# A change to a kernel

A Trainium2 kernel in raw Bass. Each change is traced through the code before it is run; then its result is given, and at the end why.

## The inputs

From the reference program:

~~~python
kernel_name = 'mk_conv_seq_d2_conv_nchw256_r4_748b8f'
~~~

The reference program's inputs, by name, type and shape:

~~~text
x: float32 [4, 64, 32, 32]
L0_conv_W_value: float32 [64, 64]
L0_conv_b_value: float32 [64]
L0_conv_W_off: float32 [64, 64]
L0_conv_b_off: float32 [64]
L0_conv_W_attn: float32 [64, 32]
L0_conv_b_attn: float32 [32]
L0_conv_W_out: float32 [64, 64]
L0_conv_b_out: float32 [64]
L1_conv_move0_bias: float32 [1, 64, 1, 1]
L1_conv_conv_w: float32 [64, 64, 3, 3]
L1_conv_bn_gamma: float32 [64]
L1_conv_bn_beta: float32 [64]
L1_conv_move1_bias: float32 [1, 64, 1, 1]
L1_conv_prelu_a: float32 [64]
L1_conv_move2_bias: float32 [1, 64, 1, 1]
~~~

## The kernel

This version passes the check below.

~~~python
from contextlib import ExitStack
import numpy as np
import concourse.bass as bass
from concourse import mybir
F32 = mybir.dt.float32
BF16 = mybir.dt.bfloat16
I32 = mybir.dt.int32
ALU = mybir.AluOpType
ACT = mybir.ActivationFunctionType
AX = mybir.AxisListType
B, C, H, W = 4, 64, 32, 32
HEADS, POINTS = 8, 4
HD = C // HEADS
HP = HEADS * POINTS
NQ = H * W
PAIR = 2
G = B // PAIR
P = PAIR * C
YH = 2
RH = H // YH
HALF = RH * W
NCH = HALF // P
TAPS = 4
NT = TAPS * TAPS
TAP0 = -2
VECTOR_LINES = (2, 3)
GPSIMD_ROWS = (0, 1, 2)
GPSIMD_PAIRS = (0, 1)
VP = H + TAPS
HW = W // 2
SEG = HW + TAPS - 1
CP = W + 2
K = 3
BN_EPS = 1e-5
p_bv, p_bo, p_move0, p_gamma, p_beta, p_move1, p_prelu, p_move2 = range(8)
p_off = 8
p_att = p_off + 2
NPRM = p_att + HP
def constants():
    j = np.arange(W)
    second = (j >= W // 2).astype(np.float64)
    pos = np.linspace(0.0, 1.0, W) * W - 0.5 - j - second
    sel = np.zeros((P, G, P), np.float32)
    for g in range(G):
        for i in range(PAIR):
            for h in range(HEADS):
                row = g * C + i * HP + h * POINTS
                sel[row:row + POINTS, g, i * C + h * HD:i * C + (h + 1) * HD] = 1.0
    eye = np.eye(C)
    avg = np.block([[eye, eye], [eye, eye]]) * 0.5
    diff = np.block([[eye, -eye], [-eye, eye]]) * 0.5
    rows = [pos, j + second, -j, [-(TAP0 + k) for k in range(TAPS)], [0.5, -1.5]]
    rows = np.tile(np.concatenate(rows)[None], (P, 1))
    return np.concatenate([rows, sel.reshape(P, G * P), np.eye(P), avg, diff], 1).astype(np.float32)
c_pos, c_abs, c_neg = 0, W, 2 * W
c_tap = 3 * W
c_mid = c_tap + TAPS
c_sel = c_mid + 2
c_eye = c_sel + G * P
c_avg = c_eye + P
c_dif = c_avg + P
NCONST = c_dif + P
def deformable_attention_then_binary_conv(nc, x, const, w_in, w_out, params, w_conv, w_abs, out):
    ctx = ExitStack()
    with ctx:
        def sb(name, shape, dt=F32):
            return ctx.enter_context(nc.sbuf_tensor(name, shape, dt))
        def sem(name):
            return ctx.enter_context(nc.semaphore(name))
        xs = sb("xs", [P, G, NQ])
        cst = sb("cst", [P, NCONST])
        win = sb("win", [P, 3 * PAIR * HP + P])
        wp = win[:, 0:3 * PAIR * HP].rearrange("p (k n) -> p k n", k=3)
        wv = win[:, 3 * PAIR * HP:]
        wo = sb("wo", [P, P])
        ones = sb("ones", [P, P])
        top_ones = sb("top_ones", [P, P])
        prm = sb("prm", [P, NPRM])
        wcf = sb("wcf", [P, K * K * C])
        wab = sb("wab", [P, K * K * C])
        wcb = sb("wcb", [P, K * K, P], BF16)
        vpad = sb("vpad", [P, G, VP, 2, SEG])
        u = sb("u", [P, 2, YH, HALF])
        tab = sb("tab", [P, 3, HALF])
        hat = sb("hat", [P, 2, 2 * TAPS, HALF])
        ay = sb("ay", [P, 2, TAPS, HALF])
        lsub = sb("lsub", [P, YH, HALF])
        ex = sb("ex", [P, YH, HALF])
        prob = sb("prob", [P, YH, HALF])
        lmax = sb("lmax", [P, YH, HALF // POINTS])
        lsum = sb("lsum", [P, YH, HALF // POINTS])
        lrec = sb("lrec", [P, YH, HALF // POINTS])
        a = sb("a", [P, TAPS, HALF])
        PR = 8
        prod = sb("prod", [P, PR, G, HALF])
        sum2 = sb("sum2", [P, 2, 2, G, HALF])
        sum4 = sb("sum4", [P, 2, G, HALF])
        sum8 = sb("sum8", [P, G, HALF])
        over = sb("over", [P, 2 * YH])
        overt = sb("overt", [P, 2, HALF])
        overs = sb("overs", [P, 2, HALF])
        flag = sb("flag", [1, 2])
        flagi = sb("flagi", [1, 1], I32)
        x1 = sb("x1", [P, G, NQ])
        sg = sb("sg", [P, G, CP, CP], BF16)
        wabs = sb("wabs", [P, K * K * C])
        bns = sb("bns", [P, G * YH, 6])
        mv = sb("mv", [P, 2])
        st = sb("st", [P, 16])
        spare = prod[:].rearrange("p r g n -> p (r g n)")
        def share(i, n, of=spare):
            return of[:, i * NQ:(i + n) * NQ]
        zz, zr, zq, res = (share(2 * i, 2).rearrange("p (g n) -> p g n", g=G) for i in range(4))
        gxy = share(0, 2).rearrange("p (d n) -> p d n", d=2)
        gt = share(2, 2).rearrange("p (d n) -> p d n", d=2)
        gatt, gay, ga = share(4, 1), share(5, 1), share(6, 1)
        gacc = share(0, 2, sum2[:].rearrange("p m j g n -> p (m j g n)")).rearrange("p (g n) -> p g n", g=G)
        banks = [ctx.enter_context(nc.psum_tensor(f"banks{i}", [P, G, HALF], F32)) for i in range(4)]
        bank = [banks[i // 2][:, i % 2, :] for i in range(8)]
        ps_out = [[bank[0], bank[1]], [bank[2], bank[3]]]
        ps_w = [banks[2], banks[3]]
        ps_y = [[bank[0], bank[1]], [bank[6], bank[7]]]
        ps_v = [[bank[0], bank[1]], [bank[7], bank[3]]]
        ps_off = [[bank[4], bank[5]], [bank[0], bank[1]]]
        ps_log = [bank[6], bank[3]]
        ps_att = [bank[2], bank[3]]
        ps_flag = bank[2]
        s_x = [sem(f"x_in{yh}") for yh in range(YH)]
        s_cst = sem("const_in")
        s_win = sem("weights_in")
        s_prm = sem("params_in")
        s_late = sem("late_weights_in")
        s_zero = sem("memsets_done")
        s_first = sem("first_row_set")
        s_off = sem("offsets_ready")
        s_log = sem("logits_ready")
        s_v = sem("values_ready")
        s_vp = sem("upper_values_stored")
        s_vlow = sem("lower_values_stored")
        s_u = sem("positions_ready")
        s_abs = sem("abs_ready")
        s_hat = sem("hats_ready")
        s_exp = sem("exp_ready")
        s_max = sem("max_ready")
        s_sub = sem("sub_ready")
        s_sum = sem("sums_ready")
        s_rec = sem("recips_ready")
        s_prob = sem("probs_ready")
        s_att = sem("probs_turned")
        s_ay = sem("ay_ready")
        s_a = sem("tap_weights_ready")
        s_ap = sem("last_tap_weights_ready")
        s_w = sem("spread_ready")
        s_p = sem("products_ready")
        s_s2 = sem("pair_sums_ready")
        s_s4 = sem("row_sums_ready")
        s_s8 = sem("two_rows_sums_ready")
        s_o = sem("projected")
        s_ov1 = sem("over_abs")
        s_ov = sem("over_ready")
        s_last = sem("last_pair_sums_ready")
        s_seven = sem("row_6_and_pair_ready")
        s_fps = sem("flag_summed")
        s_f1 = sem("flag_steps")
        s_flag = sem("flag_ready")
        s_x1 = sem("x1_ready")
        s_sg = sem("signs_ready")
        s_wc = sem("conv_weights_ready")
        s_wab = sem("abs_weights_ready")
        s_pre = sem("bn_constants")
        s_y = sem("conv_ready")
        s_bns = sem("bn_stats_done")
        s_mv = sem("bn_aggregated")
        s_pair = sem("bn_paired")
        s_st = sem("bn_steps")
        s_sd = sem("bn_root")
        s_k = sem("bn_scale_ready")
        s_z = sem("z_ready")
        s_r = sem("relu_ready")
        s_q = sem("line_ready")
        s_l = sem("vector_line_ready")
        s_res = sem("result_ready")
        s_done = sem("stored")
        s_ga = sem("g_weights_ready")
        s_gw = sem("g_spread_ready")
        s_gt = sem("g_probs_turned")
        s_gd = sem("g_steps")
        s_gc = sem("g_accumulated")
        s_go = sem("g_projected")
        s_gx = sem("g_x1_ready")
        s_gs = sem("g_signs_ready")
        def chunk(t, g, yh):
            return t[:, g, yh * HALF:(yh + 1) * HALF]
        def rows(ap):
            return ap.rearrange("p (y x) -> p y x", x=W)
        def along(ap, d):
            n = ap.shape[1]
            return ap.unsqueeze(1).to_broadcast([P, RH, n]) if d == 0 else ap.unsqueeze(2).to_broadcast([P, n, W])
        def sel_of(g):
            return cst[:, c_sel + g * P:c_sel + (g + 1) * P]
        def v_window(g, yh, ky, kx):
            y0 = yh * RH + ky + yh
            return vpad[:, g, y0:y0 + RH, :, kx:kx + HW].rearrange("p g y a x -> p g (y a) x")
        def values_of(g, yh):
            y0 = yh * RH - TAP0
            r = vpad[:, g, y0:y0 + RH, 0, -TAP0:]
            return bass.AP(r.tensor, r.offset, [r.ap[0], [2 * SEG, RH], [SEG + TAP0, 2], [1, HW + 1]])
        def both_halves(ap):
            r = rows(ap)
            return bass.AP(r.tensor, r.offset, [r.ap[0], [W, RH], [HW - 1, 2], [1, HW + 1]])
        def by_half_row(ap):
            return ap.rearrange("p g (n x) -> p g n x", x=HW)
        def is_gpsimds(t):
            return t % TAPS == TAPS - 1 and t // TAPS in GPSIMD_ROWS
        def weights_done(t):
            return sum(is_gpsimds(n) == is_gpsimds(t) for n in range(t + 1))
        def products_done(t, g):
            n = NT * YH - 2
            return t + 1 if t < n else n + 2 * (t - n) + g + 1
        block = ctx.enter_context(nc.Block())
        @block.sync
        def _(sp):
            for yh in range(YH):
                for g in range(G):
                    src = x[PAIR * g:PAIR * (g + 1)].rearrange("b c h w -> (b c) (h w)")
                    sp.dma_start(chunk(xs, g, yh), src[:, yh * HALF:(yh + 1) * HALF]).then_inc(s_x[yh], 16)
                if yh == 0:
                    sp.dma_start(cst[:], const).then_inc(s_cst, 16)
            sp.dma_start(wo[:], w_out).then_inc(s_late, 16)
            sp.dma_start(wcf[:], w_conv).then_inc(s_late, 16)
            sp.dma_start(wab[:], w_abs).then_inc(s_late, 16)
            n = 0
            for yh in range(YH):
                for g in range(G):
                    n += 1
                    sp.wait_ge(s_res, n)
                    dst = out[PAIR * g:PAIR * (g + 1)].rearrange("b c h w -> (b c) (h w)")
                    sp.dma_start(dst[:, yh * HALF:(yh + 1) * HALF], chunk(res, g, yh)).then_inc(s_done, 16)
            sp.wait_ge(s_done, 16 * G * YH)
        @block.tensor
        def _(pe):
            def offsets(yh):
                for d in range(2):
                    for g in range(G):
                        mm = pe.matmul(ps_off[yh][d][g * C:(g + 1) * C, :], wp[:, d, :], chunk(xs, g, yh), start=True, stop=True)
                    mm.then_inc(s_off, 1)
            def logits_bias(yh):
                pe.matmul(ps_log[yh][:], top_ones[:], prm[:, p_att:p_att + HP].unsqueeze(1).to_broadcast([P, HALF // HP, HP]),
                          start=True, stop=False, skip_group_check=True)
            def logits(yh):
                for n in range(NCH):
                    for g in range(G):
                        at = n * P + g * C
                        q = yh * HALF + n * P
                        mm = pe.matmul(ps_log[yh][:, at:at + C], xs[:, g, q:q + P], wp[:, 2, :], start=False,
                                       stop=(n == NCH - 1 and g == G - 1), skip_group_check=True)
                mm.then_inc(s_log, 1)
            def values(yh):
                for g in range(G):
                    pe.matmul(ps_v[yh][g][:], wv, chunk(xs, g, yh), start=True, stop=True).then_inc(s_v, 1)
            def turn(yh):
                pe.wait_ge(s_prob, yh + 1)
                for n in range(NCH):
                    mm = pe.transpose(ps_att[yh][:, n * P:(n + 1) * P], prob[:, yh, n * P:(n + 1) * P], cst[:, c_eye:c_eye + P])
                mm.then_inc(s_att, 1)
            def spread(t):
                pe.wait_ge(s_ap if is_gpsimds(t) else s_a, weights_done(t))
                if t >= 2:
                    pe.wait_ge(s_p, products_done(t - 2, G - 1))
                for g in range(G):
                    pe.matmul(ps_w[t % 2][:, g, :], sel_of(g), a[:, t % TAPS, :], start=True, stop=True).then_inc(s_w, 1)
            def project_two_rows(j):
                yh = j // 2
                pe.wait_ge(s_s8, j + 1)
                if j == 0:
                    pe.wait_ge(s_late, 48)
                    pe.wait_ge(s_u, 4)
                if j == 2:
                    pe.wait_ge(s_ay, 2 * TAPS)
                    pe.wait_ge(s_f1, 1)
                for g in range(G):
                    mm = pe.matmul(ps_out[yh][g][:], wo[:], sum8[:, g, :], start=(j != 1), stop=(j == 1))
                mm.then_inc(s_o, 1)
            def project_last(j):
                for g in range(G):
                    if j == 0:
                        pe.wait_ge(s_seven, g + 1)
                        pe.matmul(ps_out[1][g][:], wo[:], sum4[:, 1, g, :], start=False, stop=False)
                    else:
                        pe.wait_ge(s_last, G + g + 1)
                        pe.matmul(ps_out[1][g][:], wo[:], sum2[:, 1, 1, g, :], start=False, stop=True).then_inc(s_o, 1)
            def convolve_row(yh, g, ky, first_row, last_row):
                for kx in range(K):
                    y0 = yh * RH + first_row + ky
                    mm = pe.matmul(ps_y[yh][g][:, first_row * W:last_row * W], wcb[:, ky * K + kx, :],
                                   sg[:, g, y0:y0 + last_row - first_row, kx:kx + W], start=(ky == 0 and kx == 0),
                                   stop=(ky == K - 1 and kx == K - 1 and last_row == RH), skip_group_check=True)
                return mm
            def convolve_above(g, ky):
                convolve_row(0, g, ky, 0, RH if ky < K - 1 else RH - 1)
            def convolve_rest(g):
                convolve_row(0, g, 2, RH - 1, RH).then_inc(s_y, 1)
                for ky in range(K):
                    mm = convolve_row(1, g, ky, 0, RH)
                mm.then_inc(s_y, 1)
            pe.wait_ge(s_zero, 1)
            for n in range(2):
                pe.matmul(bank[5][:], ones[:], ones[:].unsqueeze(1).to_broadcast([P, HALF // P, P]), start=True, stop=True)
            pe.wait_ge(s_first, 2)
            pe.wait_ge(s_prm, 16)
            logits_bias(0)
            pe.wait_ge(s_win, 16)
            pe.wait_ge(s_x[0], 32)
            logits(0)
            offsets(0)
            pe.wait_ge(s_x[1], 32)
            values(0)
            pe.wait_ge(s_cst, 16)
            turn(0)
            values(1)
            for t in range(NT * YH):
                if t == 0:
                    pe.wait_ge(s_u, 2)
                if t == 1:
                    pe.wait_ge(s_sub, 1)
                    pe.wait_ge(s_vlow, 2)
                spread(t)
                if t == 2:
                    logits_bias(1)
                    logits(1)
                if t == 3:
                    pe.wait_ge(s_vp, 2)
                    offsets(1)
                if t == 11:
                    turn(1)
                if t == 14:
                    pe.wait_ge(s_ov, 4)
                    pe.wait_ge(s_ay, TAPS)
                    pe.matmul(ps_flag[0:1, 0:4], ones[:, 0:1], over[:], start=True, stop=True).then_inc(s_fps, 1)
                if t in (18, 25, 30):
                    project_two_rows((18, 25, 30).index(t))
                if t == 29:
                    pe.wait_ge(s_wc, 2)
                    pe.wait_ge(s_sg, 2)
                    for ky in range(K):
                        convolve_above(0, ky)
            project_last(0)
            convolve_above(1, 0)
            project_last(1)
            convolve_above(1, 1)
            convolve_above(1, 2)
            pe.wait_ge(s_flag, 1)
            beyond = pe.value_load(flagi[0:1, 0:1], min_val=0, max_val=1)
            with pe.If(beyond > 0):
                pe.wait_ge(s_x1, 4)
                for n in range(2 * NCH):
                    mm = pe.transpose(bank[n // NCH][:, (n % NCH) * P:(n % NCH + 1) * P],
                                      prob[:, n // NCH, (n % NCH) * P:(n % NCH + 1) * P], cst[:, c_eye:c_eye + P])
                mm.then_inc(s_gt, 1)
                with pe.Fori(0, NQ) as key:
                    pe.wait_ge(s_ga, key + 1)
                    for g in range(G):
                        for yh in range(YH):
                            mm = pe.matmul(bank[4 + 2 * yh + g][:], sel_of(g), ga[:, yh * HALF:(yh + 1) * HALF],
                                           start=True, stop=True)
                    mm.then_inc(s_gw, 1)
                pe.wait_ge(s_gc, 1)
                for yh in range(YH):
                    for g in range(G):
                        mm = pe.matmul(ps_out[yh][g][:], wo[:], chunk(gacc, g, yh), start=True, stop=True)
                mm.then_inc(s_go, 1)
                pe.wait_ge(s_gs, 4)
                for g in range(G):
                    for ky in range(K):
                        convolve_above(g, ky)
            pe.end_ifs()
            pe.wait_ge(s_p, products_done(NT * YH - 1, G - 1))
            for g in range(G):
                pe.wait_ge(s_sg, 3 + g)
                convolve_rest(g)
            pe.wait_ge(s_mv, 1)
            pe.matmul(bank[4][:, 0:2], cst[:, c_avg:c_avg + P], mv[:, 0:2], start=True, stop=True)
            pe.matmul(bank[4][:, 2:3], cst[:, c_dif:c_dif + P], mv[:, 0:1], start=True, stop=True,
                      skip_group_check=True).then_inc(s_pair, 1)
        @block.scalar
        def _(act):
            act.dma_start(prm[:], params).then_inc(s_prm, 16)
            act.dma_start(win[:], w_in).then_inc(s_win, 16)
            order = [(0, 0, 0), (0, 1, 0), (0, 0, 1), (0, 0, 2), (0, 0, 3), (0, 1, 1), (0, 1, 2), (0, 1, 3)]
            order += [(1, d, k) for d in range(2) for k in range(TAPS)]
            def distance(n):
                yh, d, k = order[n]
                act.wait_ge(s_u, 2 * yh + d + 1)
                if n >= 3:
                    act.wait_ge(s_hat, n - 2)
                nc.scalar.activation(tab[:, n % 3, :], u[:, d, yh, :], ACT.Abs, bias=cst[:, c_tap + k:c_tap + k + 1]).then_inc(s_abs, 1)
            def hats(first, last):
                distance(first)
                for n in range(first, last):
                    if n + 1 < last:
                        distance(n + 1)
                    yh, d, k = order[n]
                    act.wait_ge(s_abs, n + 1)
                    nc.scalar.activation(hat[:, yh, d * TAPS + k, :], tab[:, n % 3, :], ACT.Relu, bias=1.0, scale=-1.0).then_inc(s_hat, 1)
            act.wait_ge(s_sub, 1)
            nc.scalar.activation(ex[:, 0, :], lsub[:, 0, :], ACT.Exp).then_inc(s_exp, 1)
            act.wait_ge(s_cst, 16)
            hats(0, 1)
            hats(1, 2)
            act.wait_ge(s_prm, 16)
            act.wait_ge(s_zero, 2)
            for g in range(G):
                act.wait_ge(s_v, g + 1)
                nc.scalar.activation(values_of(g, 0), both_halves(ps_v[0][g][:]), ACT.Identity,
                                     bias=prm[:, p_bv:p_bv + 1]).then_inc(s_vp, 1)
            hats(2, 8)
            act.wait_ge(s_sub, 2)
            nc.scalar.activation(ex[:, 1, :], lsub[:, 1, :], ACT.Exp).then_inc(s_exp, 1)
            hats(8, 16)
            for n in range(2 * YH):
                yh, d = divmod(n, 2)
                if n >= 2:
                    act.wait_ge(s_ov, n - 1)
                nc.scalar.activation(overt[:, n % 2, :], u[:, d, yh, :], ACT.Abs, bias=cst[:, c_mid:c_mid + 1]).then_inc(s_ov1, 1)
                act.wait_ge(s_ov1, n + 1)
                nc.scalar.activation(overs[:, n % 2, :], overt[:, n % 2, :], ACT.Relu, bias=cst[:, c_mid + 1:c_mid + 2],
                                     accum_out=over[:, n:n + 1]).then_inc(s_ov, 1)
            act.wait_ge(s_late, 48)
            act.wait_ge(s_zero, 3)
            for i in range(PAIR):
                at = slice(i * C, (i + 1) * C)
                nc.scalar.activation(wcb[at, :, at], wcf[at, :].rearrange("p (k c) -> p k c", k=K * K), ACT.Sign).then_inc(s_wc, 1)
            nc.scalar.activation(wabs[:], wab[:], ACT.Abs, accum_out=st[:, 0:1]).then_inc(s_wab, 1)
            act.wait_ge(s_wab, 1)
            nc.scalar.activation(st[:, 1:2], st[:, 0:1], ACT.Identity, scale=1.0 / (K * K * C)).then_inc(s_pre, 1)
            nc.scalar.activation(st[:, 4:5], prm[:, p_beta:p_beta + 1], ACT.Identity, bias=prm[:, p_move1:p_move1 + 1]).then_inc(s_pre, 1)
            nc.scalar.activation(st[:, 5:6], prm[:, p_prelu:p_prelu + 1], ACT.Identity, scale=-1.0, bias=1.0).then_inc(s_pre, 1)
            act.wait_ge(s_pre, 1)
            nc.scalar.activation(st[:, 2:3], st[:, 1:2], ACT.Identity, scale=st[:, 1:2]).then_inc(s_pre, 1)
            nc.scalar.activation(st[:, 3:4], prm[:, p_gamma:p_gamma + 1], ACT.Identity, scale=st[:, 1:2]).then_inc(s_pre, 1)
            act.wait_ge(s_zero, 4)
            def signs(wait_on, done):
                for n in range(G * YH):
                    yh, g = divmod(n, G)
                    act.wait_ge(wait_on, n + 1)
                    nc.scalar.activation(sg[:, g, 1 + yh * RH:1 + (yh + 1) * RH, 1:1 + W], rows(chunk(x1, g, yh)), ACT.Sign,
                                         bias=prm[:, p_move0:p_move0 + 1]).then_inc(done, 1)
            signs(s_x1, s_sg)
            act.wait_ge(s_flag, 1)
            beyond = act.value_load(flagi[0:1, 0:1], min_val=0, max_val=1)
            with act.If(beyond > 0):
                signs(s_gx, s_gs)
            act.end_ifs()
            nc.scalar.activation(st[:, 14:15], ones[:, 0:1], ACT.Sqrt)
            act.wait_ge(s_st, 3)
            nc.scalar.activation(st[:, 8:9], st[:, 7:8], ACT.Sqrt).then_inc(s_sd, 1)
            act.wait_ge(s_k, 3)
            for n in range(G * YH):
                yh, g = divmod(n, G)
                act.wait_ge(s_z, n + 1)
                nc.scalar.activation(chunk(zr, g, yh), chunk(zz, g, yh), ACT.Relu, bias=st[:, 12:13]).then_inc(s_r, 1)
                if n not in VECTOR_LINES:
                    nc.scalar.activation(chunk(zq, g, yh), chunk(zz, g, yh), ACT.Identity, bias=st[:, 13:14],
                                         scale=prm[:, p_prelu:p_prelu + 1]).then_inc(s_q, 1)
        @block.gpsimd
        def _(pool):
            pool.memset(ones[:], 1.0).then_inc(s_zero, 1)
            pool.memset(vpad[:].rearrange("p g y a x -> p (g y a x)"), 0.0).then_inc(s_zero, 1)
            pool.memset(wcb[:].rearrange("p k c -> p (k c)"), 0.0).then_inc(s_zero, 1)
            pool.memset(sg[:].rearrange("p g y x -> p (g y x)"), 0.0).then_inc(s_zero, 1)
            def last_weight(m):
                if m not in GPSIMD_ROWS:
                    return
                yh, ky = divmod(m, TAPS)
                pool.wait_ge(s_ay, m + 1)
                pool.wait_ge(s_hat, 5 if yh == 0 else 12)
                if m >= 1:
                    pool.wait_ge(s_w, 2 * TAPS * m)
                pool.tensor_tensor(a[:, TAPS - 1, :], ay[:, yh, ky, :], hat[:, yh, TAPS - 1, :], ALU.mult).then_inc(s_ap, 1)
            last_weight(0)
            for m in range(TAPS * YH - 1):
                for j in range(2):
                    t = TAPS * m + 2 * j
                    pool.wait_ge(s_p, products_done(t + 1, G - 1))
                    if m >= 2:
                        pool.wait_ge(s_s4, m - 1)
                    pool.tensor_tensor(sum2[:, m % 2, j], prod[:, t % PR], prod[:, (t + 1) % PR], ALU.add).then_inc(s_s2, 1)
                last_weight(m + 1)
                pool.wait_ge(s_s2, 2 * m + 2)
                if m >= 2:
                    pool.wait_ge(s_s8, m // 2)
                pool.tensor_tensor(sum4[:, m % 2], sum2[:, m % 2, 0], sum2[:, m % 2, 1], ALU.add).then_inc(s_s4, 1)
                if m % 2 and m // 2 in GPSIMD_PAIRS:
                    if m > 1:
                        pool.wait_ge(s_o, m // 2)
                    pool.wait_ge(s_s4, m + 1)
                    pool.tensor_tensor(sum8[:], sum4[:, 0], sum4[:, 1], ALU.add).then_inc(s_s8, 1)
        @block.vector
        def _(dve):
            def positions(yh, d):
                dve.wait_ge(s_off, 2 * yh + d + 1)
                at = cst[:, c_pos:c_pos + W] if d == 0 else cst[:, c_pos + yh * RH:c_pos + (yh + 1) * RH]
                nc.vector.scalar_tensor_tensor(out=rows(u[:, d, yh, :]), in0=rows(ps_off[yh][d][:]),
                                               scalar=prm[:, p_off + d:p_off + d + 1], in1=along(at, d), op0=ALU.add,
                                               op1=ALU.add).then_inc(s_u, 1)
            def grouped(ap):
                return ap.rearrange("p (n k) -> p n k", k=POINTS)
            def spread_points(ap):
                return ap.unsqueeze(2).to_broadcast([P, HALF // POINTS, POINTS])
            def softmax_head(yh):
                dve.wait_ge(s_log, yh + 1)
                nc.vector.tensor_reduce(lmax[:, yh, :], grouped(ps_log[yh][:]), AX.X, ALU.max).then_inc(s_max, 1)
                dve.wait_ge(s_max, yh + 1)
                nc.vector.tensor_tensor(grouped(lsub[:, yh, :]), grouped(ps_log[yh][:]), spread_points(lmax[:, yh, :]),
                                        ALU.subtract).then_inc(s_sub, 1)
            def softmax_sum(yh):
                dve.wait_ge(s_exp, yh + 1)
                nc.vector.tensor_reduce(lsum[:, yh, :], grouped(ex[:, yh, :]), AX.X, ALU.add).then_inc(s_sum, 1)
            def softmax_recip(yh):
                dve.wait_ge(s_sum, yh + 1)
                nc.vector.reciprocal(lrec[:, yh, :], lsum[:, yh, :]).then_inc(s_rec, 1)
            def softmax_scale(yh):
                dve.wait_ge(s_rec, yh + 1)
                nc.vector.tensor_tensor(grouped(prob[:, yh, :]), grouped(ex[:, yh, :]), spread_points(lrec[:, yh, :]),
                                        ALU.mult).then_inc(s_prob, 1)
            def store_lower_values():
                dve.wait_ge(s_zero, 2)
                for g in range(G):
                    dve.wait_ge(s_v, G + g + 1)
                    nc.vector.tensor_scalar(values_of(g, 1), both_halves(ps_v[1][g][:]), prm[:, p_bv:p_bv + 1], None,
                                            ALU.add).then_inc(s_vlow, 1)
            def attend(yh, ky):
                dve.wait_ge(s_att, yh + 1)
                dve.wait_ge(s_hat, (2 if ky == 0 else 5 + ky) if yh == 0 else 13 + ky)
                nc.vector.tensor_tensor(ay[:, yh, ky, :], ps_att[yh][:], hat[:, yh, TAPS + ky, :], ALU.mult).then_inc(s_ay, 1)
            def weight(t):
                if is_gpsimds(t):
                    return
                yh, k = divmod(t, NT)
                ky, kx = divmod(k, TAPS)
                dve.wait_ge(s_ay, yh * TAPS + ky + 1)
                dve.wait_ge(s_hat, (1 if kx == 0 else 2 + kx) if yh == 0 else 9 + kx)
                if t >= TAPS:
                    dve.wait_ge(s_w, 2 * (t - TAPS + 1))
                nc.vector.tensor_tensor(a[:, t % TAPS, :], ay[:, yh, ky, :], hat[:, yh, kx, :], ALU.mult).then_inc(s_a, 1)
            def product(t):
                yh, k = divmod(t, NT)
                ky, kx = divmod(k, TAPS)
                if t == 0:
                    dve.wait_ge(s_vp, 2)
                    dve.wait_ge(s_vlow, 2)
                if t >= PR:
                    dve.wait_ge(s_s2, (t - PR) // 2 + 1)
                both = slice(0, G)
                for g in ([both] if t < NT * YH - 2 else [slice(g, g + 1) for g in range(G)]):
                    dve.wait_ge(s_w, 2 * t + g.stop)
                    nc.vector.tensor_tensor(by_half_row(prod[:, t % PR, g, :]), by_half_row(ps_w[t % 2][:, g, :]),
                                            v_window(g, yh, ky, kx), ALU.mult).then_inc(s_p, 1)
            def residual_of(yh, g, done):
                nc.vector.scalar_tensor_tensor(out=chunk(x1, g, yh), in0=ps_out[yh][g][:], scalar=prm[:, p_bo:p_bo + 1],
                                               in1=chunk(xs, g, yh), op0=ALU.add, op1=ALU.add).then_inc(done, 1)
            def residual(yh, done):
                for g in range(G):
                    residual_of(yh, g, done)
            def two_rows(j):
                dve.wait_ge(s_s4, 2 * j + 2)
                if j:
                    dve.wait_ge(s_o, j)
                nc.vector.tensor_tensor(sum8[:], sum4[:, 0], sum4[:, 1], ALU.add).then_inc(s_s8, 1)
            def last_pair(j):
                m = TAPS * YH - 1
                dve.wait_ge(s_s4, m - 1)
                for g in range(G):
                    t = TAPS * m + 2 * j
                    dve.wait_ge(s_p, products_done(t + 1, g))
                    nc.vector.tensor_tensor(sum2[:, 1, j, g, :], prod[:, t % PR, g, :], prod[:, (t + 1) % PR, g, :],
                                            ALU.add).then_inc(s_last, 1)
            def row_6_and_pair():
                dve.wait_ge(s_s4, TAPS * YH - 1)
                for g in range(G):
                    dve.wait_ge(s_last, g + 1)
                    nc.vector.tensor_tensor(sum4[:, 1, g, :], sum4[:, 0, g, :], sum2[:, 1, 0, g, :], ALU.add).then_inc(s_seven, 1)
            nc.vector.memset(top_ones[:], 0.0).then_inc(s_first, 1)
            dve.wait_ge(s_first, 1)
            nc.vector.memset(top_ones[0:1, :], 1.0).then_inc(s_first, 1)
            softmax_head(0)
            dve.wait_ge(s_cst, 16)
            dve.wait_ge(s_prm, 16)
            positions(0, 0)
            softmax_sum(0)
            softmax_recip(0)
            positions(0, 1)
            softmax_scale(0)
            attend(0, 0)
            weight(0)
            store_lower_values()
            weight(1)
            for t in range(NT * YH):
                if t % TAPS == 2 and t + 2 < NT * YH:
                    attend(*divmod((t + 2) // TAPS, TAPS))
                if t == 3:
                    softmax_head(1)
                if t == 4:
                    positions(1, 0)
                    positions(1, 1)
                if t == 6:
                    softmax_sum(1)
                if t == 7:
                    softmax_recip(1)
                if t == 8:
                    softmax_scale(1)
                if t == 17:
                    dve.wait_ge(s_fps, 1)
                    nc.vector.reduce_sum(flag[:, 0:1], ps_flag[0:1, 0:4], AX.X).then_inc(s_f1, 1)
                if t == 19:
                    dve.wait_ge(s_f1, 1)
                    nc.vector.tensor_scalar(flagi[:], flag[:, 0:1], 0.0, None, ALU.is_gt).then_inc(s_flag, 1)
                if t + 2 < NT * YH:
                    weight(t + 2)
                product(t)
                if t == 27:
                    dve.wait_ge(s_o, 2)
                    residual(0, s_x1)
                if t in (12, 20, 28) and (t - 12) // 8 not in GPSIMD_PAIRS:
                    two_rows((t - 12) // 8)
                if t == NT * YH - 2:
                    last_pair(0)
                    row_6_and_pair()
            last_pair(1)
            for g in range(G):
                dve.wait_ge(s_o, 4 + g)
                residual_of(1, g, s_x1)
            beyond = dve.value_load(flagi[0:1, 0:1], min_val=0, max_val=1)
            with dve.If(beyond > 0):
                dve.wait_ge(s_gt, 1)
                for yh in range(YH):
                    nc.vector.tensor_copy(gatt[:, yh * HALF:(yh + 1) * HALF], bank[yh][:]).then_inc(s_gd, 1)
                    for d in range(2):
                        at = cst[:, c_abs:c_abs + W] if d == 0 else cst[:, c_abs + yh * RH:c_abs + (yh + 1) * RH]
                        nc.vector.tensor_tensor(rows(gxy[:, d, yh * HALF:(yh + 1) * HALF]), rows(u[:, d, yh, :]), along(at, d),
                                                ALU.add).then_inc(s_gd, 1)
                nc.vector.memset(gacc[:].rearrange("p g n -> p (g n)"), 0.0).then_inc(s_gd, 1)
                def general_hat(axis, key, times, into, base, done):
                    dve.wait_ge(s_gd, base)
                    nc.vector.tensor_scalar(gt[:, 0, :], gxy[:, axis, :], cst[:, bass.ds(c_neg + key, 1)], 1.0, ALU.add,
                                            ALU.add).then_inc(s_gd, 1)
                    dve.wait_ge(s_gd, base + 1)
                    nc.vector.tensor_scalar(gt[:, 1, :], gt[:, 0, :], -1.0, 2.0, ALU.mult, ALU.add).then_inc(s_gd, 1)
                    dve.wait_ge(s_gd, base + 2)
                    nc.vector.tensor_tensor(gt[:, 0, :], gt[:, 0, :], gt[:, 1, :], ALU.min).then_inc(s_gd, 1)
                    dve.wait_ge(s_gd, base + 3)
                    nc.vector.scalar_tensor_tensor(out=into, in0=gt[:, 0, :], scalar=0.0, in1=times, op0=ALU.max,
                                                   op1=ALU.mult).then_inc(done, 1)
                SETUP, PER_Y, PER_X = 7, 4, 3 + G * YH
                with dve.Fori(0, H) as key_y:
                    at_y = SETUP + key_y * (PER_Y + PER_X * W)
                    general_hat(1, key_y, gatt, gay, at_y, s_gd)
                    for half in range(2):
                        with dve.Fori(0, HW) as key_x:
                            at_x = at_y + PER_Y + PER_X * HW * half + PER_X * key_x
                            general_hat(0, half * HW + key_x, gay, ga, at_x, s_ga)
                            dve.wait_ge(s_gw, W * key_y + half * HW + 1 + key_x)
                            for g in range(G):
                                first = (2 * -TAP0) * SEG + -TAP0 + half * (SEG - 1)
                                value = vpad[:, g].rearrange("p y a x -> p (y a x)")[
                                    :, bass.ds(key_y * (2 * SEG) + key_x + first, 1)]
                                for yh in range(YH):
                                    nc.vector.scalar_tensor_tensor(out=chunk(gacc, g, yh), in0=bank[4 + 2 * yh + g][:], scalar=value,
                                                                   in1=chunk(gacc, g, yh), op0=ALU.mult,
                                                                   op1=ALU.add).then_inc(s_gd, 1)
                dve.wait_ge(s_gd, SETUP + H * (PER_Y + PER_X * W))
                dve.sem_inc(s_gc, 1)
                dve.wait_ge(s_go, 1)
                dve.wait_ge(s_sg, 4)
                for yh in range(YH):
                    residual(yh, s_gx)
            dve.end_ifs()
            for n in range(G * YH):
                g, yh = divmod(n, YH)
                dve.wait_ge(s_y, n + 1)
                nc.vector.bn_stats(bns[:, n, :], ps_y[yh][g][:]).then_inc(s_bns, 1)
            dve.wait_ge(s_bns, G * YH)
            nc.vector.bn_aggr(mv[:], bns[:].rearrange("p n s -> p (n s)")).then_inc(s_mv, 1)
            dve.wait_ge(s_pair, 1)
            nc.vector.tensor_copy(st[:, 9:12], bank[4][:, 0:3]).then_inc(s_st, 1)
            dve.wait_ge(s_st, 1)
            dve.wait_ge(s_pre, 5)
            nc.vector.scalar_tensor_tensor(out=st[:, 6:7], in0=st[:, 11:12], scalar=st[:, 11:12], in1=st[:, 10:11], op0=ALU.mult,
                                           op1=ALU.add).then_inc(s_st, 1)
            dve.wait_ge(s_st, 2)
            nc.vector.tensor_scalar(st[:, 7:8], st[:, 6:7], st[:, 2:3], BN_EPS, ALU.mult, ALU.add).then_inc(s_st, 1)
            dve.wait_ge(s_sd, 1)
            nc.vector.reciprocal(st[:, 6:7], st[:, 8:9]).then_inc(s_st, 1)
            dve.wait_ge(s_st, 4)
            nc.vector.scalar_tensor_tensor(out=st[:, 8:9], in0=st[:, 6:7], scalar=st[:, 6:7], in1=st[:, 7:8], op0=ALU.mult,
                                           op1=ALU.mult).then_inc(s_st, 1)
            dve.wait_ge(s_st, 5)
            nc.vector.tensor_scalar(st[:, 11:12], st[:, 8:9], -0.5, 1.5, ALU.mult, ALU.add).then_inc(s_st, 1)
            dve.wait_ge(s_st, 6)
            nc.vector.scalar_tensor_tensor(out=st[:, 10:11], in0=st[:, 11:12], scalar=st[:, 6:7], in1=st[:, 3:4], op0=ALU.mult,
                                           op1=ALU.mult).then_inc(s_k, 1)
            dve.wait_ge(s_k, 1)
            nc.vector.scalar_tensor_tensor(out=st[:, 12:13], in0=st[:, 9:10], scalar=st[:, 10:11], in1=st[:, 4:5], op0=ALU.mult,
                                           op1=ALU.subtract, reverse1=True).then_inc(s_k, 1)
            dve.wait_ge(s_k, 2)
            nc.vector.tensor_scalar(st[:, 13:14], st[:, 12:13], prm[:, p_prelu:p_prelu + 1], prm[:, p_move2:p_move2 + 1], ALU.mult, ALU.add).then_inc(s_k, 1)
            def scaled(n):
                yh, g = divmod(n, G)
                nc.vector.scalar_tensor_tensor(out=chunk(zz, g, yh), in0=ps_y[yh][g][:], scalar=st[:, 10:11], in1=chunk(x1, g, yh),
                                               op0=ALU.mult, op1=ALU.add).then_inc(s_z, 1)
            def line(n):
                yh, g = divmod(n, G)
                dve.wait_ge(s_z, n + 1)
                nc.vector.tensor_scalar(chunk(zq, g, yh), chunk(zz, g, yh), prm[:, p_prelu:p_prelu + 1], st[:, 13:14], ALU.mult,
                                        ALU.add).then_inc(s_l, 1)
            def prelu(n):
                yh, g = divmod(n, G)
                dve.wait_ge(s_r, n + 1)
                if n in VECTOR_LINES:
                    dve.wait_ge(s_l, VECTOR_LINES.index(n) + 1)
                else:
                    dve.wait_ge(s_q, n + 1)
                nc.vector.scalar_tensor_tensor(out=chunk(res, g, yh), in0=chunk(zr, g, yh), scalar=st[:, 5:6], in1=chunk(zq, g, yh),
                                               op0=ALU.mult, op1=ALU.add).then_inc(s_res, 1)
            scaled(0)
            scaled(1)
            scaled(2)
            scaled(3)
            prelu(0)
            line(2)
            prelu(1)
            line(3)
            prelu(2)
            prelu(3)
def kernel(**inputs):
    import concourse.bacc as _bacc
    from concourse.bass_utils import run_bass_kernel_spmd as _run
    def get(name):
        return np.ascontiguousarray(inputs[name])
    def blocks(w):
        out = np.zeros((P, w.shape[1] * PAIR), w.dtype)
        for i in range(PAIR):
            out[i * w.shape[0]:(i + 1) * w.shape[0], i * w.shape[1]:(i + 1) * w.shape[1]] = w
        return out
    w_off = get("L0_conv_W_off").reshape(C, HP, 2)
    w_proj = np.stack([blocks(w_off[:, :, 0]), blocks(w_off[:, :, 1]), blocks(get("L0_conv_W_attn"))], 1)
    conv_w = get("L1_conv_conv_w")
    params = [get(n).reshape(C) for n in ("L0_conv_b_value", "L0_conv_b_out", "L1_conv_move0_bias", "L1_conv_bn_gamma",
                                          "L1_conv_bn_beta", "L1_conv_move1_bias", "L1_conv_prelu_a", "L1_conv_move2_bias")]
    arrays = {
        "x": get("x"),
        "const": constants(),
        "w_in": np.concatenate([w_proj.reshape(P, -1), blocks(get("L0_conv_W_value"))], 1),
        "w_out": blocks(get("L0_conv_W_out")),
        "params": np.concatenate([np.tile(np.stack(params, 1), (PAIR, 1)), np.tile(get("L0_conv_b_off").reshape(HP, 2), (B, 1)),
                                  np.tile(get("L0_conv_b_attn").reshape(1, HP), (P, 1))], 1),
        "w_conv": np.tile(conv_w.transpose(1, 2, 3, 0).reshape(C, K * K * C), (PAIR, 1)),
        "w_abs": np.tile(conv_w.reshape(C, C * K * K), (PAIR, 1)),
    }
    arrays = {n + "_dram": np.ascontiguousarray(v) for n, v in arrays.items()}
    nc = _bacc.Bacc("TRN2", target_bir_lowering=False, num_devices=1)
    args = [nc.dram_tensor(n, v.shape, F32, kind="ExternalInput").ap() for n, v in arrays.items()]
    args.append(nc.dram_tensor("out_dram", (B, C, H, W), F32, kind="ExternalOutput").ap())
    deformable_attention_then_binary_conv(nc, *args)
    r = _run(nc, [arrays], core_ids=[0])
    return r.results[0]["out_dram"]
~~~

## The check

Each version is built for the chip and then run in the instruction-level simulator with its race detector on. The run must end, and the outputs must be finite and agree with the reference within bounds. A version can fail by a data race, a semaphore race, a deadlock, NaN or inf, wrong values, a read of memory that it has not written, or a refusal by the build. The simulator fills memory that was never written with NaN and refuses most reads of bytes that still belong to an earlier tile.

## Change 1, to the kernel above

~~~diff
--- before.py
+++ after.py
@@ -90,7 +90,7 @@
         lmax = sb("lmax", [P, YH, HALF // POINTS])
         lsum = sb("lsum", [P, YH, HALF // POINTS])
         lrec = sb("lrec", [P, YH, HALF // POINTS])
-        a = sb("a", [P, TAPS, HALF])
+        a = sb("a", [P, 2, TAPS, HALF])
         PR = 8
         prod = sb("prod", [P, PR, G, HALF])
         sum2 = sb("sum2", [P, 2, 2, G, HALF])
@@ -213,7 +213,10 @@
         def is_gpsimds(t):
             return t % TAPS == TAPS - 1 and t // TAPS in GPSIMD_ROWS
         def weights_done(t):
-            return sum(is_gpsimds(n) == is_gpsimds(t) for n in range(t + 1))
+            row = t // TAPS
+            if is_gpsimds(t):
+                return sum(m in GPSIMD_ROWS for m in range(row + 1))
+            return t + 1 if row == 0 else TAPS - (0 in GPSIMD_ROWS) + row
         def products_done(t, g):
             n = NT * YH - 2
             return t + 1 if t < n else n + 2 * (t - n) + g + 1
@@ -268,7 +271,7 @@
                 if t >= 2:
                     pe.wait_ge(s_p, products_done(t - 2, G - 1))
                 for g in range(G):
-                    pe.matmul(ps_w[t % 2][:, g, :], sel_of(g), a[:, t % TAPS, :], start=True, stop=True).then_inc(s_w, 1)
+                    pe.matmul(ps_w[t % 2][:, g, :], sel_of(g), a[:, t // TAPS % 2, t % TAPS, :], start=True, stop=True).then_inc(s_w, 1)
             def project_two_rows(j):
                 yh = j // 2
                 pe.wait_ge(s_s8, j + 1)
@@ -331,7 +334,7 @@
                 if t == 3:
                     pe.wait_ge(s_vp, 2)
                     offsets(1)
-                if t == 11:
+                if t == 10:
                     turn(1)
                 if t == 14:
                     pe.wait_ge(s_ov, 4)
@@ -474,9 +477,9 @@
                 yh, ky = divmod(m, TAPS)
                 pool.wait_ge(s_ay, m + 1)
                 pool.wait_ge(s_hat, 5 if yh == 0 else 12)
-                if m >= 1:
-                    pool.wait_ge(s_w, 2 * TAPS * m)
-                pool.tensor_tensor(a[:, TAPS - 1, :], ay[:, yh, ky, :], hat[:, yh, TAPS - 1, :], ALU.mult).then_inc(s_ap, 1)
+                if m >= 2:
+                    pool.wait_ge(s_w, 2 * TAPS * (m - 1))
+                pool.tensor_tensor(a[:, m % 2, TAPS - 1, :], ay[:, yh, ky, :], hat[:, yh, TAPS - 1, :], ALU.mult).then_inc(s_ap, 1)
             last_weight(0)
             for m in range(TAPS * YH - 1):
                 for j in range(2):
@@ -534,15 +537,18 @@
                 dve.wait_ge(s_hat, (2 if ky == 0 else 5 + ky) if yh == 0 else 13 + ky)
                 nc.vector.tensor_tensor(ay[:, yh, ky, :], ps_att[yh][:], hat[:, yh, TAPS + ky, :], ALU.mult).then_inc(s_ay, 1)
             def weight(t):
-                if is_gpsimds(t):
-                    return
-                yh, k = divmod(t, NT)
-                ky, kx = divmod(k, TAPS)
-                dve.wait_ge(s_ay, yh * TAPS + ky + 1)
-                dve.wait_ge(s_hat, (1 if kx == 0 else 2 + kx) if yh == 0 else 9 + kx)
-                if t >= TAPS:
-                    dve.wait_ge(s_w, 2 * (t - TAPS + 1))
-                nc.vector.tensor_tensor(a[:, t % TAPS, :], ay[:, yh, ky, :], hat[:, yh, kx, :], ALU.mult).then_inc(s_a, 1)
+                dve.wait_ge(s_ay, 1)
+                dve.wait_ge(s_hat, 1 if t == 0 else 2 + t)
+                nc.vector.tensor_tensor(a[:, 0, t, :], ay[:, 0, 0, :], hat[:, 0, t, :], ALU.mult).then_inc(s_a, 1)
+            def weights(m):
+                yh, ky = divmod(m, TAPS)
+                n = TAPS - (m in GPSIMD_ROWS)
+                dve.wait_ge(s_ay, m + 1)
+                dve.wait_ge(s_hat, 1 + n if yh == 0 else 8 + n)
+                if m >= 2:
+                    dve.wait_ge(s_w, 2 * TAPS * (m - 1))
+                nc.vector.tensor_tensor(a[:, m % 2, 0:n, :], ay[:, yh, ky, :].unsqueeze(1).to_broadcast([P, n, HALF]),
+                                        hat[:, yh, 0:n, :], ALU.mult).then_inc(s_a, 1)
             def product(t):
                 yh, k = divmod(t, NT)
                 ky, kx = divmod(k, TAPS)
@@ -596,8 +602,9 @@
             store_lower_values()
             weight(1)
             for t in range(NT * YH):
-                if t % TAPS == 2 and t + 2 < NT * YH:
-                    attend(*divmod((t + 2) // TAPS, TAPS))
+                m = t // TAPS + 1
+                if t % TAPS == 1 and m < TAPS * YH:
+                    attend(*divmod(m, TAPS))
                 if t == 3:
                     softmax_head(1)
                 if t == 4:
@@ -615,8 +622,10 @@
                 if t == 19:
                     dve.wait_ge(s_f1, 1)
                     nc.vector.tensor_scalar(flagi[:], flag[:, 0:1], 0.0, None, ALU.is_gt).then_inc(s_flag, 1)
-                if t + 2 < NT * YH:
-                    weight(t + 2)
+                if t == 0:
+                    weight(2)
+                if t % TAPS == C and m < TAPS * YH:
+                    weights(m)
                 product(t)
                 if t == 27:
                     dve.wait_ge(s_o, 2)
~~~

### Trace

1. The diff, hunk by hunk.
- `a` grows from `[P, TAPS, HALF]` to `[P, 2, TAPS, HALF]`: 8192 more bytes per partition.
- `weights_done` counts increments of `s_ap` by row, and of `s_a` by tap in row 0 and by row after it.
- `spread` reads `a[:, t // TAPS % 2, t % TAPS, :]`.
- `turn(1)` moves from `t == 11` to `t == 10` on the tensor queue.
- `last_weight` writes `a[:, m % 2, TAPS - 1, :]`, with its wait on `s_w` one row looser.
- `weight(t)` serves row 0 only; the new `weights(m)` writes a row in one instruction and adds one to `s_a`.
- `attend` moves to `t % TAPS == 1`, with `m = t // TAPS + 1`.
- `weight(t + 2)` is replaced by `weight(2)` at `t == 0` and by `weights(m)` under `if t % TAPS == C and m < TAPS * YH`.

2. Does `a` still fit? The Trainium skill's SBUF page gives about 208 KiB usable, 212992 bytes. Bytes per partition:
- xs 8192, cst 742*4 = 2968, win 1280, wo/ones/top_ones 1536, prm 168: 14144.
- wcf and wab 4608, wcb 2304, vpad 2*36*2*19*4 = 10944: 32000.
- u 8192, tab 6144, hat 32768, ay 16384: 95488.
- lsub/ex/prob 12288, lmax/lsum/lrec 3072, a 16384: 127232.
- prod 32768, sum2 16384, sum4 8192, sum8 4096: 188672.
- over 16, overt/overs 8192, flags 12, x1 8192: 205084.
- sg 4624, wabs 2304, bns 96, mv 8, st 64: 212180.
That leaves 812 bytes. Rounding each tensor up to 32 bytes would add 140. By that figure it fits, narrowly; the exact limit is not printed, so a small doubt stays.

3. Row 0 taps on the vector queue. `weight(0)` and `weight(1)` run before the loop, `weight(2)` at t = 0. Their waits on `s_hat` are 1, 3 and 4. The scalar `order` gives (0,0,0), (0,1,0), (0,0,1), (0,0,2) as hats 1 to 4, so each wait covers the hat read. `ay[:, 0, 0, :]` is covered by `dve.wait_ge(s_ay, 1)`. After these, `s_a` is 3.

4. Tap 3 is the gpsimd queue's: `last_weight(0)` waits `s_ay` 1 and `s_hat` 5, writes `a[:, 0, 3, :]`, and sets `s_ap` to 1. `spread(3)` calls `weights_done(3)`: `is_gpsimds(3)` is true, row 0, so the sum over m = 0 is 1. The wait is met. `spread(0)`, `spread(1)` and `spread(2)` ask `s_a` for 1, 2 and 3, all reached.

5. Does the earlier `attend` hold in row 0? At t = 1, m is 1 and `attend(0, 1)` waits `s_att` 1 and `s_hat` 6. Hat 6 is (0,1,1), the one it reads. The scalar queue reaches it after the stores from `s_v` 1 and 2, which the tensor queue issues before its loop. `ay[:, 0, 1]` has no earlier reader.

6. Who writes row 1? The only call of `weights` stands under `if t % TAPS == C and m < TAPS * YH:`. `C` is not a local of the vector block; it comes from `B, C, H, W = 4, 64, 32, 32`, so it is 64. `TAPS` is 4, and `t % TAPS` takes only 0, 1, 2, 3. Trips: t = 0 gives 0, t = 2 gives 2, t = 14 gives 2, t = 31 gives 3. None equals 64. So no `weights(m)` instruction is ever emitted, for any m from 1 to 7.

7. Is `s_a` raised anywhere else? The printed increments are in `weight` and `weights` only. Its final value is 3.

8. The consumer: the tensor queue at t = 4 runs `pe.wait_ge(s_ap if is_gpsimds(t) else s_a, weights_done(t))`. 4 % 4 is 0, so the semaphore is `s_a`. Row is 1, and `0 in GPSIMD_ROWS` is 1, so `weights_done(4)` is 4 - 1 + 1 = 4. The wait is `s_a >= 4` with a maximum of 3. The tensor queue stops there for good.

9. Do the other queues get stuck with it? The vector queue at t = 4 issues `positions(1, 0)` and `positions(1, 1)`; `offsets(1)` was issued after `spread(3)`, so these finish. `product(4)` then waits `s_w` at 2*4 + 2 = 10; four spreads gave 8. It stops. The gpsimd queue makes both pair sums of row 0 from `s_p` 2 and 4, runs `last_weight(1)` on `s_ay` 2, forms `sum4[:, 0]`, and then waits `s_p` 6, which stays at 4. The sync queue waits on `s_res` 1, which comes from `prelu(0)` far behind `product(4)`. Nothing raises `s_a` again.

10. Could something fail before that point? `spread(0)` takes banks 4 and 5 after `s_u` 2. `spread(1)` takes 6 and 7 after `s_sub` 1 and `s_vlow` 2. `logits_bias(1)` takes bank 3 after the same `s_vlow` 2; `offsets(1)` takes banks 0 and 1 after `s_vp` 2. `last_weight(1)` writes `a[:, 1, 3, :]`, which no instruction has yet read; its hat 4 is covered by `s_hat` 5 and `ay[:, 0, 1]` by `s_ay` 2. No unordered pair turns up in this stretch.

11. The remaining places, briefly. In `weights`, the broadcast `in0` is `[P, n, HALF]`, the shape of `hat[:, yh, 0:n, :]`, but it is never built. `turn(1)` at t = 10 is behind the stalled wait. The missing writes of `a[:, 1, 0:3, :]` would be an unwritten read, but `spread(4)` cannot get past its wait to make it.

12. Weighing. The missed call is certain on every schedule: the `s_a >= 4` wait cannot be met and the tensor, vector, gpsimd and sync queues all end waiting. The slim SBUF margin is the only competing risk, and the sum favours a fit. The forecast is a hang at the fifth spread.

Verdict before the run: it deadlocks (chance of passing: 2 in 100).

### Result

The version deadlocked.

~~~text
DeadlockException: Deadlock detected!
simulate(): machine quiescent with 12 timeline(s) still parked — deadlock:
  The program has branches, so an instruction said to be still to come may never run.
  Core 0: PE is stuck at I-134 (EventSemaphore, just before kernel.py:274): tap_weights_ready (Sem124) is 3 and must be >= 4. Everything found on this core that adds to it has run; DVE I-663 (TensorTensor, kernel.py:542) is the last in program order.
  Core 0: PL is stuck at I-567 (TensorTensor, kernel.py:490): products_ready (Sem127) is 4 and must be >= 6. DVE I-686 (TensorTensor, kernel.py:563) would add 1, but DVE is stuck at it; 29 more instructions would add to it.
  Core 0: DVE is stuck at I-686 (TensorTensor, kernel.py:563): spread_ready (Sem126) is 8 and must be >= 10. PE I-135 (Matmult, kernel.py:274) would add 1, but comes 1 instruction afte
~~~

## Trying a fix

Step 6 found it: `t % TAPS == C` compares with 64. The message agrees: PE, at I-134, has `tap_weights_ready` at 3 and needs 4. The test must hold once per row, after `attend`; 2 does. No other printed line misuses `C`; the message's end is cut.

~~~diff
--- before.py
+++ after.py
@@ -625,5 +625,5 @@
                 if t == 0:
                     weight(2)
-                if t % TAPS == C and m < TAPS * YH:
+                if t % TAPS == 2 and m < TAPS * YH:
                     weights(m)
                 product(t)
~~~

Rows 1 to 7 are now written at t = 2, 6, ..., 26, one trip after their `attend`. `s_a` climbs from 3 to 10, and `weights_done(28)` asks for 10. The wait `2 * TAPS * (m - 1)` covers every reader of the reused half of `a`, and those spreads precede the trip. The space total already passed the build. The remaining risk is the broadcast multiply, which has never been built; its shapes agree, so a pass is likely. Chance of passing: 93 in 100.

The patched version passed the check.

The pass confirms that the weight rows 1 to 7 are now written and counted before their spreads, and that the tensors fit and the broadcast multiply builds; the version was not run on a chip. The patch cures the fault: one constant changes, no line with a wait is added, and the change's double buffer, row-wide writes and earlier `turn(1)` stay. No run tested those hunks one by one.

## Why change 1 failed

The rule comes from the code: a `wait_ge` whose increments cannot reach its value never ends. Before the change, `if t + 2 < NT * YH:` called `weight(t + 2)` on every trip but the last two, and `weight` returned early only for taps 3, 7 and 11, which the gpsimd queue writes. The patched guard writes the missing tap weights as well as raising `s_a`.

A chip would hang too (not run): the Trainium skill's page on debugging hangs lists an unsatisfiable set of semaphore waits as a cause.

The trace in hindsight. The forecast was right, and steps 6 to 9 decided it.

One detail is false. Step 10 says of `last_weight(1)` that "its hat 4 is covered by `s_hat` 5"; the instruction reads `hat[:, yh, TAPS - 1, :]`, which is (0,0,3) in `order`, hat 5 by the count of step 3. The wait for 5 covers it all the same. The sum of 212180 in step 2 stands on recount.

The space doubt is settled: the program was built and simulated. The broadcast multiply of step 11, never issued in the failing version, ran in the patched version.

To carry over. When instructions that raise a semaphore are put under a new loop guard, evaluate the guard with the module's constants and count its firings. Then compare the increments issued with each value the consumer waits for.
